# A change to a kernel

A Trainium2 kernel in raw Bass. Each change is traced through the code before it is run; then its result is given, and at the end why.

## The inputs

From the reference program:

~~~python
kernel_name = 'mk_prb_d2_jaxref_r8_0c3c84'
~~~

The reference program's inputs, by name, type and shape:

~~~text
L0_attn_x: float32 [8, 512, 128]
L0_attn_Q: float32 [64, 128, 16]
L0_attn_K: float32 [64, 128, 16]
L0_attn_V: float32 [64, 128, 16]
L0_attn_W: float32 [128, 64, 16]
L0_ffn_router_weight: float32 [32, 128]
L0_ffn_e_score_bias: float32 [32]
L0_ffn_gate_up_proj: float32 [32, 128, 128]
L0_ffn_down_proj: float32 [32, 128, 64]
L0_ffn_shared_gate_w: float32 [128, 128]
L0_ffn_shared_up_w: float32 [128, 128]
L0_ffn_shared_down_w: float32 [128, 128]
L1_attn_norm_w: float32 [128]
L1_attn_Wq: float32 [128, 128]
L1_attn_Wk: float32 [128, 64]
L1_attn_Wv: float32 [128, 64]
L1_attn_Wo: float32 [128, 128]
L1_attn_gate: float32 []
L1_attn_log_temperature: float32 []
L1_ffn_qweights: int32 [6, 128, 128]
L1_ffn_scales: float32 [6, 128, 8]
L1_ffn_biases: float32 [6, 128]
L1_ffn_lora_a: float32 [6, 32, 128]
L1_ffn_lora_b: float32 [6, 128, 32]
L1_ffn_ln_gamma: float32 [3, 128]
L1_ffn_ln_beta: float32 [3, 128]
~~~

## The kernel

This version passes the check below. Parts that the changes do not touch are left out, as marked.

~~~python
from contextlib import ExitStack
import concourse.bass as bass
from concourse import mybir
F32 = mybir.dt.float32
F32R = mybir.dt.float32r
BF16 = mybir.dt.bfloat16
I32 = mybir.dt.int32
U32 = mybir.dt.uint32
ACT = mybir.ActivationFunctionType
ALU = mybir.AluOpType
AX = mybir.AxisListType.X
P = 128
B, T, D = 8, 512, 128
TILES = T // P
H0, DQ = 16, 64
PAIRS = H0 // 2
E, I, TOPK = 32, 64, 6
UNITS = 1 + E // 2
H1, KV1, HD1 = 4, 2, 32
QKV1 = (H1 + 2 * KV1) * HD1
# ... lines 21 to 31 left out
G = 4
ROUNDS0 = B * PAIRS
# ... lines 34 to 40 left out
TURNS = 5
VHALVES = H0 * DQ // 512
FILLS = TILES * VHALVES
RROWS = 3
# ... lines 45 to 61 left out
def build(nc, a, out_dram):
    with ExitStack() as ctx:
# ... lines 64 to 67 left out
        x_all = sb("x_all", [P, B, TILES, D])
# ... lines 69 to 74 left out
        pt1 = sb("pt1", [P, 2, TILES, TILES, P])
# ... lines 76 to 88 left out
        wo1 = sb("wo1", [P, D])
# ... lines 90 to 99 left out
        later1 = sb("later1", [P, P // HD1, P], BF16)
        hide0 = sb("hide0", [P, DQ], BF16)
        hide1 = sb("hide1", [P, HD1], BF16)
# ... lines 103 to 107 left out
        xt_hi = sb("xt_hi", [P, 2, T], F32R)
        xt_lo = sb("xt_lo", [P, 2, T], F32R)
        qk_hi = sb("qk_hi", [P, 2, 2, T], F32R)
        qk_lo = sb("qk_lo", [P, 2, 2, T], F32R)
# ... lines 112 to 114 left out
        rinv1 = sb("rinv1", [P, H1 * TILES])
        with ExitStack() as units:
            hm_third = units.enter_context(nc.sbuf_tensor("hm_third", [P, 2, T], F32R))
        probs = sb("probs", [P, 2 * HALF])
        xn = probs[:, 2 * T:3 * T].rearrange("p (t d) -> p t d", d=D)
        sg_third = probs[:, 3 * T:4 * T]
        rrow = sb("rrow", [P, RROWS, T])
        pt = sb("pt", [P, 2, TILES, TILES, P])
        yt = sb("yt", [P, PAIRS, T])
# ... lines 124 to 129 left out
        crow = sb("crow", [P, CROWS, T])
        sg_two = sb("sg", [P, 2, T])
# ... lines 132 to 134 left out
        acc_cols = rrow[:, 2, :]
# ... lines 136 to 141 left out
        ss1 = sb("ss1", [P, G, TILES * (H1 + KV1)])
        rn1 = sb("rn1", [P, G, TILES * (H1 + KV1)])
# ... lines 144 to 152 left out
        flat_pt = pt[:, :, :, :, :].rearrange("p h j t q -> p (h j t q)")
        flat_yt = yt[:, :, :].rearrange("p n t -> p (n t)")
        flat_crow = crow[:, :, :].rearrange("p n t -> p (n t)")
        flat_rrow = rrow[:, :, :].rearrange("p n t -> p (n t)")
# ... lines 157 to 165 left out
        xn1 = [rows(room[g][:, 0:T]) for g in range(G)]
        ht = [room[g][:, T:2 * T] for g in range(G)]
        gt = [room[g][:, 2 * T:3 * T] for g in range(G)]
        zn = [rows(room[g][:, 3 * T:4 * T]) for g in range(G)]
        qkv1 = [rows(room[g][:, 4 * T:6 * T]) for g in range(G)]
        kn1 = [rows(room[g][:, 6 * T:7 * T]) for g in range(G)]
        y1t = [room[g][:, 7 * T:8 * T] for g in range(G)]
        QK = (H1 + KV1) * HD1
        sq1 = [rows(room[g][:, 6 * T:6 * T + TILES * QK]) for g in range(G)]
        psum = ctx.enter_context(nc.psum_tensor("psum", [P, 8, 512], F32))
        bank = [psum[:, i, :] for i in range(8)]
        TURN_BANK = [4, 5, 4, 5, 4]
        SUMS = bank[5]
        ACC = bank[7]
        def rows_bank(b):
# ... lines 181 to 193 stand in the diff
        wqkv_loaded = [sem(f"wqkv_loaded{i}") for i in range(3)]
        router_loaded = sem("router_loaded")
        gu_loaded = sem("gu_loaded")
        lora_loaded = sem("lora_loaded")
        w1_loaded = sem("w1_loaded")
        w1_taken = sem("w1_taken")
        w_loaded = sem("w_loaded")
        ident_ready = sem("ident_ready")
        mask_ready = sem("mask_ready")
        pool_setup = sem("pool_setup")
        wqkv_hi_ready = sem("wqkv_hi_ready")
        wqkv_lo_ready = sem("wqkv_lo_ready")
        rw_hi_ready = sem("rw_hi_ready")
# ... lines 207 to 222 left out
        rl_ready = sem("rl_ready")
# ... lines 224 to 239 left out
        pt_ready = sem("pt_ready")
        pt4_ready = sem("pt4_ready")
        spread_ready = sem("spread_ready")
        sums_turned = sem("sums_turned")
        rrow_ready = sem("rrow_ready")
# ... lines 245 to 248 left out
        y_divided = sem("y_divided")
        y_done = sem("y_done")
# ... lines 251 to 265 left out
        rows_done = sem("rows_done")
        rows_ready = sem("rows_ready")
# ... lines 268 to 285 left out
        stored = sem("stored")
# ... lines 287 to 295 left out
        def turn_count(n, s):
            return n * TURNS + [1, 2, 5, 4, 3][s]
        def turned_rows(n):
            return pt1 if n >= ROUNDS0 and n % 2 else pt
        block = ctx.enter_context(nc.Block())
        x_v = a["x"].rearrange("b (t p) d -> b p t d", p=P)
        out_v = out_dram.rearrange("b (t p) d -> b p t d", p=P)
        GROUPS = B // G
# ... lines 304 to 315 left out
        GU_PIECES = [slice(0, 5), slice(5, 9), slice(9, 13), slice(13, UNITS)]
        DOWN_PIECES = [slice(0, 9), slice(9, UNITS)]
        WQKV_PIECES = [(slice(0, 2), slice(0, 1)), (slice(2, 3), slice(0, PAIRS)), (slice(0, 2), slice(1, PAIRS))]
        late_loads = [
            (down_raw[:, :, :], a["down"]), (w_out0[:, :, :], a["w_out0"]),
            (wqkv1[:, :], a["wqkv1"]), (norm_w[:, :], a["norm_w"]), (wo1[:, :], a["wo1"]),
# ... lines 322 to 330 left out
        def _(sp):
            def load_x(b):
                sp.dma_start(x_all[:, b, :, :], x_v[b, :, :, :]).then_inc(x_loaded[b], 16)
            wqkv_v = a["wqkv"].rearrange("p (a b n) -> p a b n", a=3, n=P)
            load_x(0)
            for i, (ab, pairs) in enumerate(WQKV_PIECES):
                sp.dma_start(wqkv_raw[:, ab, pairs, :], wqkv_v[:, ab, pairs, :]).then_inc(wqkv_loaded[i], 16)
                if i == 0:
                    sp.dma_start(rw_raw[:, :], a["router"]).then_inc(router_loaded, 16)
                    sp.dma_start(ebias[:, :], a["ebias"].partition_broadcast(P)).then_inc(router_loaded, 16)
            sp.dma_start(gu_raw[:, :, :], a["gu"]).then_inc(gu_loaded, 16)
            for dst, src in late_loads:
                sp.dma_start(dst, src).then_inc(w_loaded, 16)
            for b in range(1, B):
                load_x(b)
            def store_weights(b):
                sp.wait_ge(combt_ready, b + 1)
                sp.dma_start(weights[b, :, :].rearrange("e (t q) -> (e t) q", q=P), combt).then_inc(combt_stored, 16)
                sp.wait_ge(combt_stored, 16 * (b + 1))
            def spread_weights(b, u):
                m = b * (UNITS - 1) + u - 1
                if m >= CROWS:
                    sp.wait_ge(hm_ready, m - CROWS + 1)
                for h in range(2):
                    sp.dma_start(crow[h * I:(h + 1) * I, m % CROWS, :],
                                 weights[b, 2 * (u - 1) + h, :].partition_broadcast(I)).then_inc(crow_loaded[m % CROWS], 16)
            def store_sums(b):
                sp.wait_ge(rinv0_copied, b + 1)
                sp.dma_start(sums[b, :, :, :].rearrange("p h (t q) -> (p h t) q", q=P), rinv0_rows).then_inc(rinv0_stored, 16)
            def spread_sums0(b, p):
                n = b * PAIRS + p
                if n >= RROWS:
                    sp.wait_ge(y_divided, n - RROWS + 1)
                for h in range(2):
                    sp.dma_start(rrow[h * DQ:(h + 1) * DQ, n % RROWS, :], sums[b, p, h, :].partition_broadcast(DQ)).then_inc(rrow0_loaded[n % RROWS], 16)
            for b in range(B):
# ... lines 367 to 371 left out
                sp.wait_ge(rinv0_stored, 16 * (b + 1))
                for u in range(2, UNITS):
                    if u + CROWS < UNITS:
                        spread_weights(b, u + CROWS)
                    if u in SUMS_AFTER:
                        spread_sums0(b, SUMS_AFTER.index(u))
                    if b == 0:
                        sp.wait_ge(y_done, PAIRS)
                        if u == 2:
                            for dst, src in lora_loads:
                                sp.dma_start(dst, src).then_inc(lora_loaded, 16)
                if b == 0:
                    sp.wait_ge(hm_ready, UNITS - 1)
                    sp.wait_ge(y_divided, PAIRS)
# ... lines 386 to 395 stand in the diff
            pool.memset(mhalf[:, :], -0.5).then_inc(pool_setup, 1)
            setup.n += 1
            setup.step(pool.memset(ident[:, :], 0.0))
            pool.affine_select(out=ident[:, :], in_=ident[:, :], compare_op=ALU.not_equal, fill=1.0, base=0,
                               pattern=[[-1, P]], channel_multiplier=1).then_inc(ident_ready, 1)
            def inv_sqrt0(b):
                s = slice(b * TILES, (b + 1) * TILES)
                pool.wait_ge(var_ready, b + 2)
                pool.tensor_tensor(rstd[:, s], var[:, s], mhalf[:, s], ALU.pow).then_inc(rstd_ready, 1)
            def causal_pieces(later, hide, k):
                for h in range(P // k):
                    rows_h = slice(h * k, (h + 1) * k)
                    setup.step(pool.affine_select(out=later[rows_h, :, :], in_=later[rows_h, :, :], compare_op=ALU.is_ge, fill=1.0,
                                                  base=0, pattern=[[-k, P // k], [1, P]], channel_multiplier=-1))
# ... lines 410 to 413 left out
            for half in range(2):
                s = slice(half * TILES // 2, (half + 1) * TILES // 2)
                pool.wait_ge(var_ready, half + 1)
# ... lines 417 to 419 left out
            def spread_sums1(n):
# ... lines 421 to 423 left out
                heads = rinv1[:, :].rearrange("p (h t) -> p t h", h=H1)
                pool.tensor_copy(spread[:, :, :].rearrange("p t (h m) -> p t h m", h=H1),
                                 heads.unsqueeze(3).to_broadcast([P, TILES, H1, HD1])).then_inc(spread_ready, 1)
            def divide_pair(b, p):
# ... lines 428 to 430 left out
                pool.tensor_tensor(yt[:, p, :], yt[:, p, :], rrow[:, n % RROWS, :], ALU.mult).then_inc(y_divided, 1)
# ... lines 432 to 447 left out
            def second_layer_masks():
# ... lines 449 to 453 left out
                causal_pieces(later1, hide1, HD1)
            def bias_part(part):
                pool.wait_ge(w1_loaded, W1_LOADS)
                rest = slice(32 * part, 32 * part + 32) if part else slice(0, P)
# ... lines 458 to 462 left out
            def second_layer_weights():
# ... lines 464 to 466 left out
                setup.step(pool.tensor_scalar(wf, wf, 1.0 / 7.5, -1.0, ALU.mult, ALU.add))
                setup.step(pool.tensor_tensor(wf, wf, qs, ALU.mult))
                pool.wait_ge(lora_taken, 2)
                pool.tensor_tensor(lin[:, :, :], lin[:, :, :], wf, ALU.add).then_inc(lin_ready, 1)
            def inv_sqrt1(b):
                s = slice(b * TILES, (b + 1) * TILES)
                pool.wait_ge(x1_var_ready, b + 1)
                setup.step(pool.tensor_tensor(rstd[:, s], var[:, s], mhalf[:, s], ALU.pow))
                pool.tensor_tensor(nmr[:, s], nmean[:, s], rstd[:, s], ALU.mult)
                setup.step(pool.tensor_tensor(rsmall[:, 1, s], rstd[:, s], rstd[:, s], ALU.mult))
                setup.step(pool.tensor_tensor(rsmall[:, 1, s], rsmall[:, 1, s], mv[:, s, 1], ALU.mult))
                setup.step(pool.tensor_scalar(rsmall[:, 1, s], rsmall[:, 1, s], EPS_RMS, None, ALU.add))
# ... lines 479 to 492 left out
            for q in range(GROUPS):
                n0 = q * G
                def inv_sqrt(k, g):
                    s = slice((n0 + g) * TILES, (n0 + g + 1) * TILES)
                    pool.wait_ge(var1_ready, (q * BLOCKS + k) * G + g + 1)
                    setup.step(pool.tensor_tensor(rstd[:, s], var[:, s], mhalf[:, s], ALU.pow))
                    pool.tensor_tensor(nmr[:, s], nmean[:, s], rstd[:, s], ALU.mult).then_inc(nmr_ready, 1)
                def add_rows1(g):
                    pool.wait_ge(tr1_done[g], q + 1)
                    pool.tensor_tensor(xn1[g], xn1[g], x_all[:, n0 + g, :, :], ALU.add).then_inc(xr_ready[g], 1)
                def inv_norms(g, half):
                    c = slice(half * TILES // 2 * (H1 + KV1), (half + 1) * TILES // 2 * (H1 + KV1))
                    pool.wait_ge(ss1_ready, n0 + g + 1)
                    pool.tensor_tensor(rn1[:, g, c], ss1[:, g, c], mhalf[:, 0:TILES // 2 * (H1 + KV1)], ALU.pow).then_inc(rn1_ready, 1)
                def norm_qk(g):
                    pool.wait_ge(rn1_ready, 2 * (n0 + g) + 2)
                    rn = rn1[:, g, :].rearrange("p (t h) -> p t h", t=TILES)
                    setup.step(pool.tensor_tensor(rn[:, :, 0:H1], rn[:, :, 0:H1], temp1[:, 1:2].unsqueeze(1).to_broadcast([P, TILES, H1]), ALU.mult))
                    qv = qkv1[g][:, :, 0:H1 * HD1].rearrange("p t (h d) -> p t h d", d=HD1)
                    kv = qkv1[g][:, :, H1 * HD1:QK].rearrange("p t (h d) -> p t h d", d=HD1)
                    pool.tensor_tensor(qv, qv, rn[:, :, 0:H1].unsqueeze(3).to_broadcast([P, TILES, H1, HD1]), ALU.mult)
                    kn_v = kn1[g].rearrange("p t (h r d) -> p t h r d", r=H1 // KV1, d=HD1)
                    for r in range(H1 // KV1):
                        last = pool.tensor_tensor(kn_v[:, :, :, r, :], kv,
                                                  rn[:, :, H1:H1 + KV1].unsqueeze(3).to_broadcast([P, TILES, KV1, HD1]), ALU.mult)
# ... lines 518 to 550 left out
                for g in range(G):
# ... lines 552 to 554 left out
                    if g < G - 1:
                        pool.wait_ge(rrow_ready, n0 + g + 1)
                        pool.wait_ge(y_ready, copied1(n0 + g + 1))
                        pool.tensor_tensor(y1t[g], y1t[g], rrow[:, 0, :], ALU.mult).then_inc(y_divided, 1)
        @block.scalar
        def _(act):
# ... lines 561 to 571 left out
            for half in range(2):
                c = slice(half * T // 2, (half + 1) * T // 2)
                act.wait_ge(tr_done, half + 1)
                act.activation(xt_hi[:, 0, c], bank[4 + half][:, 0:T // 2], ACT.Copy).then_inc(xt_hi_ready, 1)
# ... lines 576 to 580 left out
            def second_layer_weights():
                act.wait_ge(w_loaded, W_LOADS)
                act.activation(wqkv1[:, :], wqkv1[:, :], ACT.Copy, scale=norm_w[:, 0:1])
                act.activation(wo1[:, :], wo1[:, :], ACT.Copy, scale=gate1[:, 0:1]).then_inc(act_setup, 1)
# ... lines 585 to 587 left out
            def router_exps(b):
                act.wait_ge(rl_ready, b + 1)
# ... lines 590 to 593 left out
            def exps(rnd, c):
                act.wait_ge(max_ready, max_count(rnd, c))
                for t in CHUNKS[c]:
                    for h in range(2):
                        w, o, s = P * (t + 1), SCORE_COL[t], slice(h * TILES + t, h * TILES + t + 1)
                        last = act.activation(probs[:, h * HALF + PROB[t]:h * HALF + PROB[t] + w], bank[score_bank(rnd, c) + h][:, o:o + w],
                                              ACT.Exp, bias=mneg[:, s], accum_out=rsum[:, rnd % 2, s])
                last.then_inc(exp_done, 1)
            def take_values(b, fills):
                for f in fills:
                    t, half = f // VHALVES, f % VHALVES
                    act.wait_ge(v_done, b * FILLS + f + 1)
                    act.activation(v_all[:, t, half * 512:(half + 1) * 512], bank[4 + f % 2], ACT.Copy).then_inc(v_taken, 1)
# ... lines 607 to 612 left out
            def take_tile1(rnd):
                act.wait_ge(turned, turn_count(rnd, 4))
                act.activation(turned_rows(rnd)[:, :, 0:2, 1, :], bank[TURN_BANK[4]].rearrange("p (h j q) -> p h j q", h=2, q=P), ACT.Copy).then_inc(pt4_ready, 1)
            def take_sums1(n):
                act.wait_ge(sums_turned, n + 1)
                act.wait_ge(y_divided, ROUNDS0 + n)
                act.activation(rrow[:, 0, :], SUMS, ACT.Copy).then_inc(rrow_ready, 1)
# ... lines 620 to 622 left out
            def copy_y(n):
                act.wait_ge(y_done, n + 1)
# ... lines 625 to 644 left out
            def first_layer(b):
# ... lines 646 to 679 left out
                for u in range(UNITS):
# ... lines 681 to 683 left out
                    if b == B - 1:
                        if u in ROWS1_AFTER:
                            act.wait_ge(y_done, ROUNDS0)
                            norm_rows1(0, ROWS1_AFTER.index(u))
                        if u - 1 in TURN1_AFTER:
                            take_ht(0, TURN1_AFTER.index(u - 1), 4)
# ... lines 690 to 703 left out
            def take_ht(q, g, first=0):
                act.wait_ge(tr1_done[g], q + 1)
                act.activation(ht[g], bank[first + g], ACT.Copy).then_inc(ht_ready[g], 1)
            def norm_rows1(n0, g):
                act.wait_ge(x1_rstd_ready, n0 + g + 1)
                for t in range(TILES):
                    k = (n0 + g) * TILES + t
                    last = act.activation(xn1[g][:, t, :], x_all[:, n0 + g, t, :], ACT.Identity, scale=rstd[:, k:k + 1], bias=nmr[:, k:k + 1])
# ... lines 712 to 719 left out
            for q in range(GROUPS):
                n0 = q * G
                def take_qkv1(g):
# ... lines 723 to 725 left out
                    for t in range(TILES):
                        k = (n0 + g) * TILES + t
                        last = act.activation(qkv1[g][:, t, :], o[:, t * QKV1:(t + 1) * QKV1], ACT.Copy, scale=rsmall[:, 0, k:k + 1])
# ... lines 729 to 739 left out
                if q:
                    take_ht(q, 2)
# ... lines 742 to 749 left out
                take_ht(q, 3)
# ... lines 751 to 777 left out
                def copy_y1(g):
                    act.wait_ge(y_done, ROUNDS0 + n0 + g + 1)
                    act.activation(y1t[g], bank[6], ACT.Copy).then_inc(y_ready, 1)
                for r in range(2 * G + 1):
                    n, g, first = ROUNDS0 + n0 * 2 + r, r // 2, r % 2 == 0
                    if r == 0:
                        for c in range(NCH):
                            exps(n, c)
                    if first and g + 1 < G:
                        round_q(ROUNDS0 + n0 + g + 1, 1.0)
                    if r:
                        take_tile1(n - 1)
                    if 0 < r < 2 * G:
                        exps(n, 0)
                    if first and g + 1 < G:
# ... lines 793 to 802 stand in the diff
                            copy_y1(g - 1)
                    if 0 < r < 2 * G:
                        exps(n, 1)
                if q + 1 < GROUPS:
                    take_ht(q + 1, 1)
        @block.vector
        def _(dve):
            chain = Chain(dve, dve_chain, 0)
            def stats0(b):
                dve.wait_ge(x_loaded[b], 16)
                for t in range(TILES):
                    last = dve.bn_stats(stats[:, b * TILES + t, :], x_all[:, b, t, :])
                chain.step(last)
            def variances0(b):
                s = slice(b * TILES, (b + 1) * TILES)
# ... lines 818 to 820 left out
                dve.tensor_scalar(var[:, s], mv[:, s, 1], EPS, None, ALU.add).then_inc(var_ready, 1)
            def norm_tile(b, t, dst):
                return dve.tensor_scalar(dst[:, t, :], x_all[:, b, t, :], mv_b[:, b, t, 0:1], rstd_b[:, b, t:t + 1], ALU.subtract, ALU.mult)
# ... lines 824 to 844 left out
            def take_logits(b):
# ... lines 846 to 850 left out
                dve.tensor_tensor(rl[:, :, :], lg, over_experts(sm), ALU.add).then_inc(rl_ready, 1)
            def route_probabilities(b):
                dve.wait_ge(rexp_done, b + 1)
                chain.step(dve.tensor_reduce(sm, rexp[:, :, :], AX, ALU.add))
                chain.step(dve.reciprocal(ri, sm))
                chain.step(dve.tensor_tensor(rl[:, :, :], rexp[:, :, :], over_experts(ri), ALU.mult))
                chain.step(dve.tensor_tensor(chosen, rl[:, :, :], ebias[:, :].unsqueeze(1).to_broadcast([P, TILES, E]), ALU.add))
# ... lines 858 to 867 left out
            def route_weights(b):
# ... lines 869 to 871 left out
                chain.step(dve.tensor_tensor(comb[:, :, :], comb[:, :, :], rl[:, :, :], ALU.mult))
                chain.step(dve.tensor_reduce(sm, comb[:, :, :], AX, ALU.add))
                chain.step(dve.tensor_scalar(sm, sm, NORM_MIN, None, ALU.max))
            def route_divide():
                chain.step(dve.reciprocal(ri, sm))
                dve.tensor_tensor(comb_et, comb[:, :, :], over_experts(ri), ALU.mult).then_inc(comb_ready, 1)
# ... lines 878 to 892 left out
            def rest_q(n, scale):
                dve.wait_ge(qk_hi_ready, n * 2 + 1)
                dve.scalar_tensor_tensor(qk_lo[:, n % 2, 0, :], qk_banks(n)[0], scale, qk_hi[:, n % 2, 0, :].bitcast(F32),
                                         ALU.mult, ALU.subtract).then_inc(qk_lo_ready, 1)
# ... lines 897 to 899 left out
            def take_turned(rnd, steps):
                for s in steps:
                    dve.wait_ge(turned, turn_count(rnd, s))
                    dve.tensor_copy(turned_rows(rnd)[:, s % 2, :, 3 - s // 2, :], bank[TURN_BANK[s]].rearrange("p (j q) -> p j q", q=P)).then_inc(pt_ready, 1)
            mneg_h = mneg[:, :].rearrange("p (h t) -> p h t", h=2)
            def row_maxima(rnd, c):
                dve.wait_ge(scored, rnd * NCH + c + 1)
                for t in CHUNKS[c]:
                    b, o = score_bank(rnd, c), SCORE_COL[t]
                    last = dve.tensor_reduce(mneg_h[:, :, t], psum[:, b:b + 2, o:o + P * (t + 1)], AX, ALU.max, negate=True)
                last.then_inc(max_ready, 1)
            def invert_sums(rnd):
                p = rnd % PAIRS
                dst = rinv0[:, p * 2 * TILES:(p + 1) * 2 * TILES]
                if rnd >= ROUNDS0:
                    dst = rinv1[:, rnd % 2 * 2 * TILES:(rnd % 2 + 1) * 2 * TILES]
                    if rnd % 2 == 0 and rnd > ROUNDS0:
                        dve.wait_ge(spread_ready, (rnd - ROUNDS0) // 2)
                dve.wait_ge(exp_done, rnd * NCH + NCH)
                dve.reciprocal(dst, rsum[:, rnd % 2, :]).then_inc(rinv_ready, 1)
            def first_variances(half):
                s = slice(half * TILES // 2, (half + 1) * TILES // 2)
# ... lines 922 to 924 left out
                dve.tensor_scalar(var[:, s], mv[:, s, 1], EPS, None, ALU.add).then_inc(var_ready, 1)
            stats0(0)
            for half in range(2):
                first_variances(half)
            split_wqkv(0)
            first_norm_rows()
            for half in range(2):
                c = slice(half * T // 2, (half + 1) * T // 2)
                dve.wait_ge(xt_hi_ready, half + 1)
                dve.tensor_tensor(xt_lo[:, 0, c], bank[4 + half][:, 0:T // 2], xt_hi[:, 0, c].bitcast(F32), ALU.subtract).then_inc(xt_lo_ready, 1)
# ... lines 935 to 941 left out
            def gate(n, u):
                dve.wait_ge(silu_done, n + 1)
                dve.tensor_tensor(sg[u % 3], sg[u % 3], UNIT_BANKS[u % 2][1], ALU.mult).then_inc(su_done, 1)
# ... lines 945 to 947 left out
            def hidden(b, u):
# ... lines 949 to 951 left out
                dve.tensor_tensor(sg[u % 3], sg[u % 3], crow[:, m % CROWS, :], ALU.mult).then_inc(hm_ready, 1)
            def add_rows(b):
                dve.wait_ge(acc_turned, b + 1)
                x = x_all[:, b, :, :].rearrange("p t d -> p (t d)")
                dve.tensor_tensor(x, x, rows_bank(b), ALU.add).then_inc(x1_ready, 1)
            def first_layer(b):
# ... lines 958 to 982 left out
                for u in range(UNITS):
# ... lines 984 to 993 left out
                    if 0 < b < B - 1 and u == STATS1_AFTER:
                        row_stats(b - 1, x_all[:, b - 1, :, :], x1_var_ready)
# ... lines 996 to 1004 left out
            def row_stats(b, src, out_sem):
                s = slice(b * TILES, (b + 1) * TILES)
# ... lines 1007 to 1012 left out
                dve.tensor_scalar(nmean[:, s], mv[:, s, 0], -1.0, None, ALU.mult)
                dve.tensor_scalar(var[:, s], mv[:, s, 1], EPS, None, ALU.add).then_inc(out_sem, 1)
            def norm_rows1(n0, g):
                dve.wait_ge(x1_rstd_ready, n0 + g + 1)
                for t in range(TILES):
                    k = (n0 + g) * TILES + t
                    last = dve.tensor_scalar(xn1[g][:, t, :], x_all[:, n0 + g, t, :], mv[:, k, 0:1], rstd[:, k:k + 1], ALU.subtract, ALU.mult)
# ... lines 1020 to 1029 left out
            for q in range(GROUPS):
                n0 = q * G
                def square_qk(g):
                    dve.wait_ge(qkv1_ready, n0 + g + 1)
                    chain.step(dve.tensor_tensor(sq1[g], qkv1[g][:, :, 0:QK], qkv1[g][:, :, 0:QK], ALU.mult))
                    chain.step(dve.tensor_reduce(ss1[:, g, :].rearrange("p (t h) -> p t h", t=TILES), sq1[g].rearrange("p t (h d) -> p t h d", d=HD1), AX, ALU.add))
                    dve.tensor_scalar(ss1[:, g, :], ss1[:, g, :], EPS_L2 * EPS_L2, None, ALU.max).then_inc(ss1_ready, 1)
                def add_hidden(k, g):
                    dve.wait_ge(f_done, (q * (BLOCKS - 1) + k) * G + g + 1)
                    dve.scalar_tensor_tensor(ht[g], bank[g], bias_col[:, 2 * k + 1:2 * k + 2], ht[g], ALU.add, ALU.add).then_inc(h_ready, 1)
                def take_ffn(g):
                    dve.wait_ge(ffn_done, n0 + g + 1)
                    dve.wait_ge(xr_ready[g], q + 1)
                    x = xn1[g].rearrange("p t d -> p (t d)")
                    dve.tensor_tensor(x, x, bank[g], ALU.add).then_inc(ffn_ready, 1)
# ... lines 1045 to 1077 left out
                def add_attention(g, n0=n0):
                    dve.wait_ge(rows_done, n0 + g + 1)
                    dve.tensor_tensor(x_all[:, n0 + g, :, :].rearrange("p t d -> p (t d)"), rows1_bank(g), xn1[g].rearrange("p t d -> p (t d)"),
                                      ALU.add).then_inc(rows_ready, 1)
                for r in range(2 * G + 1):
# ... lines 1083 to 1095 left out
                    if q + 1 < GROUPS and r == 2 * G:
                        dve.wait_ge(rows_ready, n0 + 2)
                        norm_rows1(n0 + G, 1)
                    if r:
                        take_turned(n - 1, [3, 2])
                    if q == 0 and r in (3, 5):
                        b = B - 2 + r // 4
                        dve.wait_ge(x1_ready, b + 1)
                        row_stats(b, x_all[:, b, :, :], x1_var_ready)
                    if q + 1 < GROUPS and r == 2 * G - 1:
                        dve.wait_ge(rows_ready, n0 + 1)
                        norm_rows1(n0 + G, 0)
                    if 0 < r < 2 * G:
                        row_maxima(n, 2)
                    if r == 1 or first and 0 < g < G - 1:
                        rest_k(ROUNDS0 + n0 + g + 1)
# ... lines 1112 to 1117 stand in the diff
                    stats1(q + 1, 0, 0)
                dve.wait_ge(y_done, ROUNDS0 + n0 + G)
                dve.wait_ge(rrow_ready, n0 + G)
                dve.tensor_tensor(y1t[G - 1], bank[6], rrow[:, 0, :], ALU.mult).then_inc(y_divided, 1)
                if q + 1 < GROUPS:
                    stats1(q + 1, 0, 1)
                add_attention(G - 1)
                if q + 1 < GROUPS:
                    dve.wait_ge(rows_ready, n0 + G)
                    norm_rows1(n0 + G, G - 1)
                    stats1(q + 1, 0, 2)
        @block.tensor
        def _(pe):
            mm = nc.tensor.matmul
            K = dict(skip_group_check=True)
# ... lines 1133 to 1137 left out
            def keep_at_work(times):
                for _ in range(times):
                    mm(bank[0][:, 0:P], ident[:, :], ident[:, :], start=True, stop=True)
            keep_at_work(WARM)
            def add_lora():
                pe.wait_ge(lora_loaded, 16 * len(lora_loads))
                o = psum[:, 4:6, :].rearrange("p b n -> p (b n)")
                for i in range(NLIN):
                    last = mm(o[:, i * D:(i + 1) * D], la[:, i, :], lb[:, i, :], start=True, stop=True)
# ... lines 1147 to 1152 left out
            def project_values(b, fills):
                for f in fills:
                    t, half = f // VHALVES, f % VHALVES
# ... lines 1156 to 1161 left out
                    c, n = slice(t * P, (t + 1) * P), PAIRS // VHALVES
                    w = [v[:, 2, half * n:(half + 1) * n, :].rearrange("p n m -> p (n m)") for v in (wqkv_hi, wqkv_lo)]
                    split_matmul(nc, bank[4 + f % 2], (xt_hi[:, b % 2, c], xt_lo[:, b % 2, c]), w, True, True).then_inc(v_done, 1)
            def score_chunk(rnd, c, buf, head_rows, later, hide):
                hi, lo = qk_hi[:, buf, :, :], qk_lo[:, buf, :, :]
                k = head_rows[0].stop - head_rows[0].start
                for i, t in enumerate(CHUNKS[c]):
                    w, o = P * (t + 1), SCORE_COL[t]
                    qs_, ks = slice(t * P, (t + 1) * P), slice(0, w)
                    for n, (ql, kl) in enumerate(((hi, hi), (hi, lo), (lo, hi))):
                        for h, r in enumerate(head_rows):
                            mm(bank[score_bank(rnd, c) + h][:, o:o + w], ql[r, 0, qs_], kl[r, 1, ks], start=i == 0 and n == 0, stop=False, **K)
                for t in CHUNKS[c]:
                    o = SCORE_COL[t] + P * t
                    for piece in range(P // k):
                        for h, r in enumerate(head_rows):
                            last = mm(bank[score_bank(rnd, c) + h][:, o + piece * k:o + (piece + 1) * k], later[r, piece, :], hide[r, :],
                                      start=False, stop=True, **K)
                last.then_inc(scored, 1)
            def turn_step(rnd, s):
                pe.wait_ge(exp_done, exp_count(rnd, [0, 0, 1, 1, 2][s]))
                if s < 2 and rnd:
                    pe.wait_ge(pt_ready, rnd * (TURNS - 1) - s)
                if s == 1 and rnd > ROUNDS0:
                    pe.wait_ge(rrow_ready, (rnd - ROUNDS0) // 2)
                if s == 4:
                    pe.wait_ge(pt_ready, rnd * (TURNS - 1) + 1)
                if s == 2:
                    pe.wait_ge(pt4_ready, rnd + 1)
                if s == 3:
                    pe.wait_ge(pt_ready, rnd * (TURNS - 1) + 2)
# ... lines 1193 to 1195 left out
                for i, (h, t, j) in enumerate(blocks):
# ... lines 1197 to 1199 left out
            def turn_sums1(n):
                pe.wait_ge(spread_ready, n + 1)
                pe.wait_ge(pt_ready, (ROUNDS0 + 2 * n + 2) * (TURNS - 1) - 1)
                transpose_rows(SUMS, spread).then_inc(sums_turned, 1)
            def turn_sums0(b):
                pe.wait_ge(rinv_ready, (b + 1) * PAIRS)
                pe.wait_ge(pt_ready, (b + 1) * PAIRS * (TURNS - 1))
                nc.tensor.transpose(SUMS[0:PAIRS * 2 * TILES, 0:P], rinv0[:, :], ident[:, :]).then_inc(rinv0_turned, 1)
            def weigh_values(Y, rnd, heads, m):
                pe.wait_ge(pt4_ready, rnd + 1)
                pe.wait_ge(pt_ready, (rnd + 1) * (TURNS - 1))
                for k in range(TILES):
                    first = max(k, 1)
                    for i, (rows_t, v) in enumerate(heads):
                        c = i * m
                        last = mm(Y[c:c + m, first * P:T], v(k), rows_t[:, k, first:TILES, :].rearrange("p t q -> p (t q)"),
                                  start=(k == 0), stop=(k == TILES - 1), tile_position=(0, c), **K)
                for i, (rows_t, v) in enumerate(heads):
                    c = i * m
                    last = mm(Y[c:c + m, 0:P], v(0), rows_t[:, 3, 2, :], start=False, stop=True, tile_position=(0, c), **K)
                last.then_inc(y_done, 1)
            ROWS0 = [slice(0, DQ), slice(DQ, 2 * DQ)]
            def weigh_pair(n):
                p = n % PAIRS
                weigh_values(bank[6], n, [(pt[:, h, :, :, :], lambda k, c=p * P + h * DQ: v_all[:, k, c:c + DQ]) for h in range(2)], DQ)
# ... lines 1225 to 1235 left out
            def unit_down(b, u):
# ... lines 1237 to 1243 left out
                split_matmul(nc, ACC, (down_hi[:, u, :], down_lo[:, u, :]), (hm_hi[u % 3], hm_lo[u % 3]), u == 0, False, **K).then_inc(down_done, 1)
            def project_out(b, i):
                pe.wait_ge(y_divided, b * PAIRS + 2 * i + 2)
                for p in (2 * i, 2 * i + 1):
                    last = mm(ACC, w_out0[:, p, :], yt[:, p, :], start=False, stop=(p == PAIRS - 1), **K)
# ... lines 1249 to 1254 left out
            def turn_rows(q, g, first=0):
                pe.wait_ge(row1_ready[g], q + 1)
                transpose_rows(bank[first + g], xn1[g]).then_inc(tr1_done[g], 1)
# ... lines 1258 to 1267 left out
            def router_logits(b):
# ... lines 1269 to 1273 left out
                for t in range(TILES):
                    c = slice(t * P, (t + 1) * P)
                    last = split_matmul(nc, logits_bank(b)[:, t * E:(t + 1) * E], (xt_hi[:, b % 2, c], xt_lo[:, b % 2, c]), (rw_hi[:, :], rw_lo[:, :]), True, True)
                last.then_inc(logits_done, 1)
            def turn_weights(b):
                pe.wait_ge(comb_ready, b + 1)
                nc.tensor.transpose(bank[7][:, 0:P], rexp[:, :, :].rearrange("p t e -> p (t e)"), ident[:, :]).then_inc(combt_done, 1)
            def score0(n, c):
                score_chunk(n, c, n % 2, ROWS0, later0, hide0)
            def first_chunks(b):
                n = b * PAIRS
                pe.wait_ge(qk_lo_ready, n * 2 + 2)
                if b:
                    pe.wait_ge(su_done, b * UNITS)
                score0(n, 0)
            def slot(n, head):
                p = n % PAIRS
                b = n // PAIRS
# ... lines 1292 to 1298 stand in the diff
                if p < PAIRS - 1:
                    pe.wait_ge(y_ready, n - 1) if p > 1 else pe.wait_ge(qk_lo_ready, n * 2 + 1)
                    project_qk(n + 1, [0])
                pe.wait_ge(qk_lo_ready, n * 2 + 2)
                pe.wait_ge(exp_done, exp_count(n - 1, 2))
                score0(n, 0)
                turn_step(n - 1, 4)
                if p == 1:
                    pe.wait_ge(acc_copied, b) if b else pe.wait_ge(rl_ready, 1)
                if p < PAIRS - 1:
                    project_qk(n + 1, [1])
                else:
                    turn_weights(b)
                    pe.wait_ge(y_ready, n - 1)
# ... lines 1313 to 1319 left out
                if p < PAIRS - 1:
                    pe.wait_ge(qk_lo_ready, (n + 1) * 2 + 1)
                elif b:
                    pe.wait_ge(x1_ready, b)
                weigh_pair(n - 1)
            def first_head(b):
                if b:
                    project_out(b - 1, 0)
                    unit_down(b - 1, UNITS - 3)
                    project_out(b - 1, 1)
                    unit_down(b - 1, UNITS - 2)
                    unit_down(b - 1, UNITS - 1)
                first_chunks(b)
                if b:
# ... lines 1334 to 1339 stand in the diff
                if b:
                    project_out(b - 1, 3).then_inc(acc_done, 1)
            def units(b):
                n = (b + 1) * PAIRS - 1
                turn_step(n, 0)
                turn_step(n, 1)
                pe.wait_ge(exp_done, exp_count(n, 2))
                half_unit(b, 0, 0)
                turn_step(n, 4)
                half_unit(b, 0, 1).then_inc(gu_done, 1)
                turn_step(n, 3)
                turn_step(n, 2)
                project_unit(b, 1)
                pe.wait_ge(y_ready, n)
                weigh_pair(n)
                turn_sums0(b)
                for u in range(2, UNITS):
                    project_unit(b, u)
                    if b < B - 1:
# ... lines 1359 to 1362 left out
                        if u == QK_AFTER:
                            pe.wait_ge(y_ready, n + 1)
                            pe.wait_ge(rl_ready, b + 2)
# ... lines 1366 to 1398 left out
            def lin_in(q, k, g):
# ... lines 1400 to 1403 left out
                mm(bank[g], bias_on[0:96, :], bias_bf[0:96, 2 * k, :].unsqueeze(1).to_broadcast([96, TILES, D]), start=True, stop=False, **K)
                for t in range(TILES):
                    last = mm(bank[g][:, t * P:(t + 1) * P], ht[g][:, t * P:(t + 1) * P], lin[:, 2 * k, :], start=False, stop=True, **K)
# ... lines 1407 to 1414 left out
            lin_in(0, 0, 1)
            project_out(B - 1, 1)
            lin_in(0, 0, 2)
            unit_down(B - 1, UNITS - 1)
            project_out(B - 1, 2)
            for q in range(GROUPS):
                n0 = q * G
                def turn_q(g):
                    pe.wait_ge(qkn_ready, n0 + g + 1)
                    transpose_rows(bank[6], qkv1[g][:, :, 0:H1 * HD1]).then_inc(qk_done, 1)
                def turn_k(g):
                    transpose_rows(bank[7], kn1[g]).then_inc(qk_done, 1)
                def weigh_batch(g):
# ... lines 1428 to 1433 stand in the diff
                        pe.wait_ge(qkv1_ready, n0 + g)
                    elif q == 0:
                        pe.wait_ge(acc_copied, B)
                    else:
                        pe.wait_ge(y_divided, ROUNDS0 + n0)
                        pe.wait_ge(rows_ready, n0 - 1)
                    o = psum[:, 6:8, :].rearrange("p b n -> p (b n)")
                    for t in range(TILES):
                        last = mm(o[:, t * QKV1:(t + 1) * QKV1], ht[g][:, t * P:(t + 1) * P], wqkv1[:, :], start=True, stop=True)
                    last.then_inc(qkv1_done, 1)
                def turn_norm(k, g):
                    pe.wait_ge(zn_ready, (q * BLOCKS + k) * G + g + 1)
                    if g > 1:
# ... lines 1447 to 1449 left out
                    elif q and g:
                        pe.wait_ge(rrow_ready, n0)
                    transpose_rows(bank[4 + g % 2], zn[g]).then_inc(znt_done, 1)
                def lin_out(k, g):
                    pe.wait_ge(gt_ready, (q * BLOCKS + k) * G + g + 1)
                    if k < BLOCKS - 1:
                        mm(bank[g], lin[:, 2 * k + 1, :], gt[g], start=True, stop=True).then_inc(f_done, 1)
                        return
                    mm(bank[g], bias_on[0:96, :], bias_bf[0:96, NLIN - 1, :].unsqueeze(1).to_broadcast([96, TILES, D]), start=True, stop=False, **K)
                    for t in range(TILES):
                        c = slice(t * P, (t + 1) * P)
                        mm(bank[g][:, c], ht[g][:, c], ident[:, :], start=False, stop=False, **K)
                        last = mm(bank[g][:, c], gt[g][:, c], lin[:, NLIN - 1, :], start=False, stop=True, **K)
# ... lines 1463 to 1503 left out
                lin_out(1, 3)
                lin_in(q, 2, 2)
                turn_norm(2, 0)
                lin_in(q, 2, 3)
                turn_norm(2, 1)
                lin_out(2, 0)
                lin_out(2, 1)
                turn_norm(2, 2)
                turn_norm(2, 3)
                def output_rows(g, n0=n0):
                    pe.wait_ge(rrow_ready, n0 + g + 1)
                    pe.wait_ge(y_divided, ROUNDS0 + n0 + g + 1)
                    for t in range(TILES):
# ... lines 1517 to 1522 stand in the diff
                pe.wait_ge(qk_lo_ready, (ROUNDS0 + n0) * 2 + 2)
                for g in range(2):
                    pe.wait_ge(ffn_ready, n0 + g + 1)
                score1(0, 0)
                score1(0, 1)
                lin_out(2, 2)
                lin_out(2, 3)
                pe.wait_ge(exp_done, exp_count(ROUNDS0 + n0 * 2, 0))
                score1(0, 2)
                for r in range(2 * G + 1):
                    n, g, first = ROUNDS0 + n0 * 2 + r, r // 2, r % 2 == 0
                    if r:
                        turn_step(n - 1, 0)
# ... lines 1536 to 1545 left out
                    if first and 0 < g < G - 1:
                        if g > 1:
                            pe.wait_ge(rows_ready, n0 + g - 1)
# ... lines 1549 to 1551 left out
                    if r == 2 * G and q + 1 < GROUPS:
# ... lines 1553 to 1557 left out
                        pe.wait_ge(exp_done, exp_count(n, 1))
                        turn_q(1)
                        turn_k(1)
                    if r == 1:
                        pe.wait_ge(ffn_ready, n0 + G)
                    if 0 < r < 2 * G:
                        score1(r, 1)
                        pe.wait_ge(exp_done, exp_count(n, 0))
                        score1(r, 2)
                    if r == 2 * G and q + 1 < GROUPS:
                        turn_rows(q + 1, 1)
                    if first and g:
                        turn_sums1(n0 + g - 1)
                        if g + 1 < G:
# ... lines 1572 to 1578 stand in the diff
                        pe.wait_ge(qk_lo_ready, (ROUNDS0 + n0 + 1) * 2 + 2)
                        turn_acc(B - 1)
# ... lines 1581 to 1587 stand in the diff
    import numpy as _np
    import concourse.bacc as _bacc
    from concourse import mybir as _mybir
    from concourse.bass_utils import run_bass_kernel_spmd as _run
    g = {k: _np.asarray(v) for k, v in inputs.items()}
    def heads_first(w):
        return w.transpose(1, 2, 0).reshape(D, H0 * DQ)
    gu = g["L0_ffn_gate_up_proj"].reshape(E // 2, 2, 2, I, D)
    gu = gu.transpose(4, 0, 2, 1, 3).reshape(D, E // 2, 2 * P)
    shared = _np.concatenate([g["L0_ffn_shared_gate_w"], g["L0_ffn_shared_up_w"]], 0).T.reshape(D, 1, 2 * P)
    dn = g["L0_ffn_down_proj"].transpose(0, 2, 1).reshape(E // 2, P, D).transpose(1, 0, 2)
    shared_dn = g["L0_ffn_shared_down_w"].T.reshape(P, 1, D)
    lay = {
        "x": g["L0_attn_x"],
        "wqkv": _np.concatenate([heads_first(g[f"L0_attn_{n}"]) for n in "QKV"], 1),
        "w_out0": g["L0_attn_W"].transpose(2, 1, 0).reshape(PAIRS, P, D).transpose(1, 0, 2),
        "router": g["L0_ffn_router_weight"].T,
# ... lines 1605 to 1609 left out
        "wo1": g["L1_attn_Wo"],
# ... lines 1611 to 1616 left out
        "bias_col": g["L1_ffn_biases"].T,
        "bias_row": g["L1_ffn_biases"],
        "ln_g": g["L1_ffn_ln_gamma"].T,
        "ln_b": g["L1_ffn_ln_beta"].T,
# ... lines 1621 to 1627 left out
    out = nc.dram_tensor("out_rows", (B, T, D), F32, kind="ExternalOutput").ap()
# ... lines 1629 to 1631 left out
~~~

## The check

Each version is built for the chip and then run in the instruction-level simulator with its race detector on. The run must end, and the outputs must be finite and agree with the reference within bounds. A version can fail by a data race, a semaphore race, a deadlock, NaN or inf, wrong values, a read of memory that it has not written, or a refusal by the build. The simulator fills memory that was never written with NaN and refuses most reads of bytes that still belong to an earlier tile.

## Change 1, to the kernel above

~~~diff
--- before.py
+++ after.py
@@ -181,13 +181,15 @@
             return bank[6] if b < B - 1 else bank[7]
         UNIT_BANKS = [bank[0:2], bank[2:4]]
         def qk_banks(n):
-            if n < ROUNDS0 and n % PAIRS < 2:
+            if n < ROUNDS0 and n % PAIRS < 2 and n != 1:
                 return (bank[4], bank[5]) if n % PAIRS == 0 else (bank[6], bank[5])
             return bank[6], bank[7]
         def logits_bank(b):
             return bank[5] if b else bank[7]
         def rows1_bank(g):
             return bank[3] if g == G - 1 else bank[7]
+        def last_banks(half):
+            return (bank[0], bank[2]) if half else (bank[6], bank[3])
         def copied1(n):
             return ROUNDS0 + n - n // G
         x_loaded = [sem(f"x_loaded{i}") for i in range(B)]
@@ -386,10 +388,14 @@
                     for dst, src in w1_loads:
                         sp.dma_start(dst, src).then_inc(w1_loaded, 16)
                     sp.wait_ge(lin_ready, 1)
-            for b in range(B):
+            for b in range(B - 1):
                 sp.wait_ge(rows_ready, b + 1)
                 sp.dma_start(out_v[b, :, :, :], x_all[:, b, :, :]).then_inc(stored, 16)
-            sp.wait_ge(stored, 16 * B)
+            for half in range(2):
+                t = slice(half * TILES // 2, (half + 1) * TILES // 2)
+                sp.wait_ge(rows_ready, B + half)
+                sp.dma_start(out_v[B - 1, :, t, :], x_all[:, B - 1, t, :]).then_inc(stored, 16)
+            sp.wait_ge(stored, 16 * (B + 1))
         @block.gpsimd
         def _(pool):
             setup = Chain(pool, pool_setup, 0)
@@ -793,10 +799,9 @@
                         round_k(ROUNDS0 + n0 + g + 1)
                     if 0 < r < 2 * G:
                         exps(n, 2)
-                    if r == 2 * G:
+                    if r == 2 * G and q + 1 < GROUPS:
                         load_table(ACT.Gelu)
-                        if q + 1 < GROUPS:
-                            take_ht(q + 1, 0)
+                        take_ht(q + 1, 0)
                     if first and g:
                         take_sums1(n0 + g - 1)
                         if g < G:
@@ -1112,6 +1117,17 @@
                     if 0 < r < 2 * G:
                         row_maxima(n, 1)
                 add_attention(G - 2)
+                if q + 1 == GROUPS:
+                    dve.wait_ge(rrow_ready, n0 + G)
+                    halves = [slice(h * T // 2, (h + 1) * T // 2) for h in range(2)]
+                    for h, c in enumerate(halves):
+                        dve.wait_ge(y_done, ROUNDS0 + n0 + G + h)
+                        dve.tensor_tensor(y1t[G - 1][:, c], last_banks(h)[0][:, c], rrow[:, 0, c], ALU.mult).then_inc(y_divided, 1)
+                    x, past = (v.rearrange("p t d -> p (t d)") for v in (x_all[:, B - 1, :, :], xn1[G - 1]))
+                    for h, c in enumerate(halves):
+                        dve.wait_ge(rows_done, n0 + G + h)
+                        dve.tensor_tensor(x[:, c], last_banks(h)[1][:, c], past[:, c], ALU.add).then_inc(rows_ready, 1)
+                    break
                 if q + 1 < GROUPS:
                     dve.wait_ge(rows_ready, n0 + G - 1)
                     norm_rows1(n0 + G, G - 2)
@@ -1292,7 +1308,7 @@
                 if p == 0:
                     head()
                     return
-                if p == 1:
+                if p == 1 and b:
                     pe.wait_ge(qk_lo_ready, n * 2 + 2)
                 turn_step(n - 1, 0)
                 turn_step(n - 1, 1)
@@ -1334,6 +1350,8 @@
                     project_out(b - 1, 2)
                 score0(b * PAIRS, 1)
                 pe.wait_ge(v_taken, (b + 1) * FILLS)
+                if b == 0:
+                    pe.wait_ge(rl_ready, 1)
                 project_qk(b * PAIRS + 1, range(2))
                 pe.wait_ge(exp_done, exp_count(b * PAIRS, 0))
                 score0(b * PAIRS, 2)
@@ -1428,6 +1446,24 @@
                     v1 = (H1 + KV1) * HD1
                     weigh_values(bank[6], ROUNDS0 + (n0 + g) * 2 + 1,
                                  [((pt, pt1)[j][:, h, :, :, :], lambda k, c=v1 + j * HD1: qkv1[g][:, k, c:c + HD1]) for j in range(2) for h in range(2)], HD1)
+                def weigh_last(g):
+                    v1 = (H1 + KV1) * HD1
+                    rnd = ROUNDS0 + (n0 + g) * 2 + 1
+                    pe.wait_ge(pt4_ready, rnd + 1)
+                    pe.wait_ge(pt_ready, (rnd + 1) * (TURNS - 1))
+                    heads = [((pt, pt1)[j][:, h, :, :, :], v1 + j * HD1) for j in range(2) for h in range(2)]
+                    for half in range(2):
+                        Y = last_banks(half)[0]
+                        for k in range(2 * half + 2):
+                            lo, hi = max(k, 1, 2 * half), 2 * half + 2
+                            for i, (rows_t, c) in enumerate(heads):
+                                last = mm(Y[i * HD1:(i + 1) * HD1, lo * P:hi * P], qkv1[g][:, k, c:c + HD1], rows_t[:, k, lo:hi, :].rearrange("p t q -> p (t q)"),
+                                          start=(k == 0), stop=(k == 2 * half + 1), tile_position=(0, i * HD1), **K)
+                        if half == 0:
+                            for i, (rows_t, c) in enumerate(heads):
+                                last = mm(Y[i * HD1:(i + 1) * HD1, 0:P], qkv1[g][:, 0, c:c + HD1], rows_t[:, 3, 2, :], start=False, stop=True,
+                                          tile_position=(0, i * HD1), **K)
+                        last.then_inc(y_done, 1)
                 def project_qkv(g):
                     pe.wait_ge(ht_ready[g], q + 1)
                     if g:
@@ -1517,6 +1553,13 @@
                         c = slice(t * P, (t + 1) * P)
                         last = mm(rows1_bank(g)[:, c], y1t[g][:, c], wo1[:, :], start=True, stop=True)
                     last.then_inc(rows_done, 1)
+                def last_rows(g):
+                    for half in range(2):
+                        pe.wait_ge(y_divided, ROUNDS0 + n0 + g + 1 + half)
+                        for t in range(2 * half, 2 * half + 2):
+                            c = slice(t * P, (t + 1) * P)
+                            last = mm(last_banks(half)[1][:, c], y1t[g][:, c], wo1[:, :], start=True, stop=True)
+                        last.then_inc(rows_done, 1)
                 def score1(r, c):
                     head_rows = [slice((2 * (r % 2) + h) * HD1, (2 * (r % 2) + h + 1) * HD1) for h in range(2)]
                     score_chunk(ROUNDS0 + n0 * 2 + r, c, (n0 + r // 2) % 2, head_rows, later1, hide1)
@@ -1572,7 +1615,7 @@
                             pe.wait_ge(qk_lo_ready, (ROUNDS0 + n0 + g + 1) * 2 + 1)
                         if r == 2 * G and q + 1 < GROUPS:
                             lin_in(q + 1, 0, 0)
-                        weigh_batch(g - 1)
+                        weigh_batch(g - 1) if n0 + g < B else weigh_last(g - 1)
                     if not first and g:
                         output_rows(g - 1)
                     if q == 0 and r == 1:
@@ -1581,7 +1624,7 @@
                 if q + 1 < GROUPS:
                     turn_rows(q + 1, 2)
                     lin_in(q + 1, 0, 1)
-                output_rows(G - 1)
+                output_rows(G - 1) if q + 1 < GROUPS else last_rows(G - 1)
                 if q + 1 < GROUPS:
                     lin_in(q + 1, 0, 2)
 def kernel(**inputs):
~~~

### Trace

1. The hunks in order.
 - `qk_banks`: round 1 moves from banks (6, 5) to (6, 7). The new `last_banks(half)` gives (6, 3) and (0, 2).
 - SP tail: the store of batch 7 is split in two, waiting on `rows_ready` 8 and 9. The final `stored` is 16·9.
 - ACT: the Gelu table load at r = 8 is kept only when another group follows.
 - DVE: in the last group, the division and the attention add run in halves, then `break`.
 - `slot`: the early wait at p = 1 is now only for b > 0.
 - `first_head`: for b = 0, a `rl_ready` 1 wait precedes `project_qk(1)`.
 - PE: new `weigh_last` and `last_rows`, and two call sites that choose them.

2. Round 1 in bank 7. `logits_bank(0)` is bank 7, so does `project_qk(1)` overwrite logits still being read? Their reader ends with `dve.tensor_tensor(rl[:, :, :], lg, over_experts(sm), ALU.add).then_inc(rl_ready, 1)`. The new `pe.wait_ge(rl_ready, 1)` stands before `project_qk(b * PAIRS + 1, range(2))`. The overwrite is ordered. ACC, also in bank 7, has no work before batch 0's units.

3. Can that wait hang? It needs `router_logits(0)` issued earlier on PE. It also needs DVE to reach `take_logits(0)` without needing round 1's projection or `score0(0, 2)`, which now follow the wait. The old wait on `rl_ready` 1 sat in slot 1, just before `project_qk(2, [1])`. Between `first_head(0)`'s start and that point, the printed body of `first_head` and the printed start of `slot` contain no `router_logits` call. So the logits come before the head, unless the passed `head` wraps more work. DVE's own order is in left-out lines 935 to 941 and 958 to 982. If `take_logits(0)` stood behind `rest_q(1)` or `row_maxima(0, 2)`, there would be a cycle. No printed line shows that, so a doubt remains.

4. The removed wait at p = 1, b = 0 was `qk_lo_ready` 4 before `turn_step(0, 0)` and `turn_step(0, 1)`. These write banks 4 and 5. Before, round 1's k half was in bank 5, so step 1 needed it. Now banks 4 and 5 hold round 0's projection and the values. `first_chunks(0)` waited `qk_lo_ready` 2, and `first_head` waited `v_taken` FILLS. Both banks are free.

5. Round 2's projection after it. `project_qk(2, [0])` writes bank 6 after `qk_lo_ready` 3, the q half of round 1. `project_qk(2, [1])` writes bank 7 and comes after `pe.wait_ge(qk_lo_ready, n * 2 + 2)`, which is 4. DVE's subtraction reads `qk_hi`, so that count also covers ACT's rounding read of the bank. Bank 7 is safe. For b > 0, round 8b+1 keeps banks (6, 5) and its wait.

6. Which calls reach `weigh_last`? In group 0, n0+g is 1 to 4. In group 1, it is 5, 6, 7 and then 8 at r = 8. `n0 + g < B` fails only at 8, giving `weigh_last(3)`. `last_rows(3)` runs only for q = 1. The round is ROUNDS0 + 15, and the waits on `pt4_ready` and `pt_ready` are those of `weigh_values`.

7. Products by half. Half 0:
 - k = 0 covers t 1:2 with start, and k = 1 covers t 1:2 with stop.
 - Then columns 0:128 take `rows_t[:, 3, 2, :]` with start=False.
 
 The Trainium skill's PSUM page says a starting matmul clears the bits over the whole bank in its quadrants, and that a clear bit means overwrite. Each head has M = 32 at its own quadrant (0, 32, 64, 96), so the four starts do not clear each other and columns 0:128 are overwritten correctly.
 Half 1: k = 0, 1, 2 cover t 2:4 and k = 3 covers t 3:4, in bank 0 columns 256:512. That is the causal set of the old loop. DVE reads 0:256 of bank 6 and 256:512 of bank 0, exactly what was written.

8. Are the banks free?
 - Bank 6 last held batch 6's y. `output_rows(2)` at r = 7 waited `y_divided` ROUNDS0+7. Pool gives that after `y_ready`, hence after ACT's copy of bank 6.
 - Banks 0, 2 and 3 may hold scores of round 15. Row maxima precede the exponentials, and `turn_step(15, 3)` waits for the last `exp_done`. PE starts `weigh_last` only after that.
 - `output_rows(2)` used bank 7, which the new code does not touch.
 
 No bank is left with an outstanding reader in the printed lines.

9. Engine overlap at the end. DVE divides from bank 6 while PE writes bank 0. It divides from bank 0 while PE writes bank 3, then reads bank 3 while PE writes bank 2. Could half 0's read meet half 1's write? They are in different banks at every stage. ACT's `take_sums1(7)` reads bank 5, and `rrow_ready` 8 precedes both divisions.

10. Counts for group 1.
 - `y_done`: 7 batches leave ROUNDS0+7, and the halves give +8 and +9. DVE waits ROUNDS0+8+h.
 - `y_divided`: PE waits ROUNDS0+8 and +9. Pool's last increment is +7, and DVE's first is ordered after it, since `take_sums1(7)` waits for +7 before `rrow_ready` 8. So two engines cannot race to a value.
 - `rows_done`: 7, then 8 and 9, waited as 8 and 9.
 - `rows_ready`: 7 from `add_attention(2)`, then 8 and 9; SP waits 8 and 9.
 - `stored`: 7 + 2 DMAs, 144 in total. Only the full total is waited for, so a shared DMA count is harmless.

11. Does the tail form a cycle? PE issues both y halves before waiting for a division. DVE divides both before waiting for rows. PE's first rows need only the first division. ACT's `take_sums1(7)` needs `sums_turned` 8, issued before `weigh_last`. No wait points backward.

12. Data and shapes. `last_rows` half 0 reads y1t columns 0:256 and half 1 reads 256:512, each after its division. `past` is `xn1[3]`, used by the old add. The DVE result goes to disjoint halves of `x_all[:, 7]`, and SP's slices 0:2 and 2:4 match them. Operands are fp32 with one PSUM input per DVE instruction, which is legal. `break` skips only the old final division and add, plus statements guarded by a following group.

13. ACT without the Gelu load: afterwards only `take_sums1(7)` with Copy runs. The Trainium skill's ScalarE page lists copy in every set, so nothing needs that load.

14. Weighing. The tail closes in banks, counts and arithmetic. The riskiest new access is round 1's write of bank 7, closed against overwriting by `pe.wait_ge(rl_ready, 1)`. The remaining risk is a deadlock from that wait's earlier position, which rests on unprinted DVE and startup order. The printed lines show no fault, so a pass is expected.

Verdict before the run: it passes the check (chance of passing: 82 in 100).

### Result

The version passed the check. It also gave the right result on a Trainium2 chip.

## Why change 1 passed

A near version failed with a data race:

~~~text
PsumBankConflict: PSUM bank conflict (core 0): DVE READ(psum) and the earlier PE WRITE(psum) both use PSUM bank 6, partitions 0-31, and nothing orders them: the earlier instruction is PE instruction #8407 and engine DVE is only synchronized with PE instructions through #8398.
Prior Instruction I-18186 :  PE Matmult out=[dt.float32@psum_set+3328:[[4096, 32], [1, 256]]] in=[dt.float32@pt_set+1280:[[4096, 128], [1, 256]], dt.float32@yt_set+2752:[[4096, 128], [1, 32]]] start_tensor_calc=False stop_tensor_calc=False tile_size=(128, 32) tile_position=(0, 0) 
[cut]
~~~

From that version to this one:

~~~diff
--- before.py
+++ after.py
@@ -189,4 +189,6 @@
         def rows1_bank(g):
             return bank[3] if g == G - 1 else bank[7]
+        def last_banks(half):
+            return (bank[0], bank[2]) if half else (bank[6], bank[3])
         def copied1(n):
             return ROUNDS0 + n - n // G
@@ -1121,9 +1123,9 @@
                     for h, c in enumerate(halves):
                         dve.wait_ge(y_done, ROUNDS0 + n0 + G + h)
-                        dve.tensor_tensor(y1t[G - 1][:, c], bank[6][:, c], rrow[:, 0, c], ALU.mult).then_inc(y_divided, 1)
+                        dve.tensor_tensor(y1t[G - 1][:, c], last_banks(h)[0][:, c], rrow[:, 0, c], ALU.mult).then_inc(y_divided, 1)
                     x, past = (v.rearrange("p t d -> p (t d)") for v in (x_all[:, B - 1, :, :], xn1[G - 1]))
                     for h, c in enumerate(halves):
                         dve.wait_ge(rows_done, n0 + G + h)
-                        dve.tensor_tensor(x[:, c], rows1_bank(G - 1)[:, c], past[:, c], ALU.add).then_inc(rows_ready, 1)
+                        dve.tensor_tensor(x[:, c], last_banks(h)[1][:, c], past[:, c], ALU.add).then_inc(rows_ready, 1)
                     break
                 if q + 1 < GROUPS:
@@ -1452,12 +1454,13 @@
                     heads = [((pt, pt1)[j][:, h, :, :, :], v1 + j * HD1) for j in range(2) for h in range(2)]
                     for half in range(2):
+                        Y = last_banks(half)[0]
                         for k in range(2 * half + 2):
                             lo, hi = max(k, 1, 2 * half), 2 * half + 2
                             for i, (rows_t, c) in enumerate(heads):
-                                last = mm(bank[6][i * HD1:(i + 1) * HD1, lo * P:hi * P], qkv1[g][:, k, c:c + HD1], rows_t[:, k, lo:hi, :].rearrange("p t q -> p (t q)"),
-                                          start=(half == 0 and k == 0), stop=(k == 2 * half + 1), tile_position=(0, i * HD1), **K)
+                                last = mm(Y[i * HD1:(i + 1) * HD1, lo * P:hi * P], qkv1[g][:, k, c:c + HD1], rows_t[:, k, lo:hi, :].rearrange("p t q -> p (t q)"),
+                                          start=(k == 0), stop=(k == 2 * half + 1), tile_position=(0, i * HD1), **K)
                         if half == 0:
                             for i, (rows_t, c) in enumerate(heads):
-                                last = mm(bank[6][i * HD1:(i + 1) * HD1, 0:P], qkv1[g][:, 0, c:c + HD1], rows_t[:, 3, 2, :], start=False, stop=True,
+                                last = mm(Y[i * HD1:(i + 1) * HD1, 0:P], qkv1[g][:, 0, c:c + HD1], rows_t[:, 3, 2, :], start=False, stop=True,
                                           tile_position=(0, i * HD1), **K)
                         last.then_inc(y_done, 1)
@@ -1556,5 +1559,5 @@
                         for t in range(2 * half, 2 * half + 2):
                             c = slice(t * P, (t + 1) * P)
-                            last = mm(rows1_bank(g)[:, c], y1t[g][:, c], wo1[:, :], start=True, stop=True)
+                            last = mm(last_banks(half)[1][:, c], y1t[g][:, c], wo1[:, :], start=True, stop=True)
                         last.then_inc(rows_done, 1)
                 def score1(r, c):
~~~

The easiest place to break was the last batch's tail, where PE and DVE now work in halves at the same time. DVE waits `y_done` ROUNDS0+n0+G and reads half 0. PE has by then gone on to half 1's matmuls, which that count does not cover.

In this version `Y = last_banks(half)[0]` puts half 1 in bank 0 while DVE reads bank 6. For the rows, half 0 is in bank 3 and half 1 in bank 2. No half is read in a bank that the other half writes.

The near version kept both y halves in `bank[6]` and both row halves in `rows1_bank(g)`, bank 3. Its message names a DVE read and PE matmul #8407 in bank 6, partitions 0-31, with DVE synchronized only through #8398. The matmul's output is [32, 256] at element offset 3328, which is 6·512+256: half 1's columns 256:512, with k at most 2. The columns do not overlap, but the conflict is per bank and quadrant, as the message and the Trainium skill's PSUM page both have it. The move to bank 0 comes with `start=(k == 0)` in each half, so half 1 does not depend on the bits that earlier matmuls left in bank 0.

The message as shown does not name the same overlap in bank 3.

The trace in hindsight. The forecast was right. Step 9 decided it, asking "Could half 0's read meet half 1's write?" and closing it by the separate banks; step 7 names the start flag for half 0 but not for half 1, and step 10 covers the counts.

Step 3 holds where it says "the printed body of `first_head` and the printed start of `slot` contain no `router_logits` call": the kernel and the diff together print both in full. The pass settles its open doubt: the earlier `rl_ready` wait makes no cycle.

Steps 3 and 14 rested on left-out DVE and startup lines. Step 2's order of the logits before the wait did too.

To carry over. When a last matmul result is split so that another engine reads one half while PE writes the next, check that the halves lie in different PSUM banks (or quadrants), not just different columns, and that each new bank's first matmul starts its own group.
